# Vector-engine schedule of the edge phase: matching, index building and message work in the mixed loop, with a second buffer for the dump indices

A Trainium2 kernel in raw Bass, reviewed for correctness before it was run.

## The reference

~~~python
import numpy as np
import jax
import jax.numpy as jnp
def _softmax(x, axis=-1):
    return jax.nn.softmax(x, axis=axis)
def _gelu(x):
    return jax.nn.gelu(x, approximate=True)
def _silu(x):
    return jax.nn.silu(x)
def _sigmoid(x):
    return jax.nn.sigmoid(x)
def _layernorm(x, axis=-1, eps=1e-05):
    m = jnp.mean(x, axis=axis, keepdims=True)
    v = jnp.var(x, axis=axis, keepdims=True)
    return (x - m) / jnp.sqrt(v + eps)
def _scatter_add(tgt, idx, src, axis=0):
    return tgt.at[idx].add(src)
def _segment_sum(src, seg, n):
    return jax.ops.segment_sum(src, seg, n)
kernel_name = 'mk_gnn_resnorm_d1_gnn_r64_8cc6f9'
def setup_inputs(seed: int=0):
    np.random.seed(seed)
    _w = jnp.asarray
    def _rec_inputs():
        import jax
        import jax.numpy as jnp
        _gk = jax.random.key(seed)
        x = -0.000202 + 1 * jax.random.normal(jax.random.fold_in(_gk, 1), (100000, 128), jnp.float32)
        src = jax.random.randint(jax.random.fold_in(_gk, 2), (50000,), 0, 100000, jnp.int32)
        dst = jnp.minimum((100000 * jax.random.uniform(jax.random.fold_in(_gk, 3), (50000,)) ** 2.0).astype(jnp.int32), 99999)
        _o = jnp.argsort(dst, stable=True)
        src = src[_o]
        dst = dst[_o]
        edge_attr_20 = -8.62073e-06 + 0.999901 * jax.random.normal(jax.random.fold_in(_gk, 12), (50000, 20), jnp.float32)
        edge_weight = jax.random.uniform(jax.random.fold_in(_gk, 13), (50000,), jnp.float32, 0.0, 0.999999)
        return (x, src, dst, edge_attr_20, edge_weight)
    x, src, dst, edge_attr_20, edge_weight = _rec_inputs()
    def _L0_gnn_setup():
        import jax, jax.numpy as jnp
        import numpy as np
        N_ATOMS = 50000
        N_EDGES = 25000
        N_ATOM_BASIS = 128
        N_RBF = 20
        N_FILTERS = 128
        LOG2 = 0.6931471805599453
        def ssp(x):
            return jax.nn.softplus(x) - LOG2
        key = jax.random.key(seed)
        ks = jax.random.split(key, 16)
        x = jax.random.normal(ks[0], (N_ATOMS, N_ATOM_BASIS), dtype=jnp.float32)
        f_ij = jax.random.normal(ks[1], (N_EDGES, N_RBF), dtype=jnp.float32)
        rcut_ij = jax.random.uniform(ks[2], (N_EDGES,), dtype=jnp.float32)
        idx_i = jnp.sort(jax.random.randint(ks[3], (N_EDGES,), 0, N_ATOMS))
        idx_j = jax.random.randint(ks[4], (N_EDGES,), 0, N_ATOMS)
        s = lambda fi: 1.0 / np.sqrt(fi)
        W_in2f = jax.random.normal(ks[5], (N_ATOM_BASIS, N_FILTERS), dtype=jnp.float32) * s(N_ATOM_BASIS)
        W_f1 = jax.random.normal(ks[6], (N_RBF, N_FILTERS), dtype=jnp.float32) * s(N_RBF)
        b_f1 = jnp.zeros((N_FILTERS,), dtype=jnp.float32)
        W_f2 = jax.random.normal(ks[7], (N_FILTERS, N_FILTERS), dtype=jnp.float32) * s(N_FILTERS)
        b_f2 = jnp.zeros((N_FILTERS,), dtype=jnp.float32)
        W_o1 = jax.random.normal(ks[8], (N_FILTERS, N_ATOM_BASIS), dtype=jnp.float32) * s(N_FILTERS)
        b_o1 = jnp.zeros((N_ATOM_BASIS,), dtype=jnp.float32)
        W_o2 = jax.random.normal(ks[9], (N_ATOM_BASIS, N_ATOM_BASIS), dtype=jnp.float32) * s(N_ATOM_BASIS)
        b_o2 = jnp.zeros((N_ATOM_BASIS,), dtype=jnp.float32)
        return {'x': x, 'f_ij': f_ij, 'rcut_ij': rcut_ij, 'idx_i': idx_i, 'idx_j': idx_j, 'W_in2f': W_in2f, 'W_f1': W_f1, 'b_f1': b_f1, 'W_f2': W_f2, 'b_f2': b_f2, 'W_o1': W_o1, 'b_o1': b_o1, 'W_o2': W_o2, 'b_o2': b_o2}
    _L0_gnn_all = _L0_gnn_setup()
    _L0_gnn_in = {k: v for k, v in _L0_gnn_all.items() if k in ('W_in2f', 'W_f1', 'b_f1', 'W_f2', 'b_f2', 'W_o1', 'b_o1', 'W_o2', 'b_o2')}
    del _L0_gnn_all
    return {'x': x, 'src': src, 'dst': dst, 'edge_attr_20': edge_attr_20, 'edge_weight': edge_weight, 'L0_gnn_W_in2f': _L0_gnn_in['W_in2f'], 'L0_gnn_W_f1': _L0_gnn_in['W_f1'], 'L0_gnn_b_f1': _L0_gnn_in['b_f1'], 'L0_gnn_W_f2': _L0_gnn_in['W_f2'], 'L0_gnn_b_f2': _L0_gnn_in['b_f2'], 'L0_gnn_W_o1': _L0_gnn_in['W_o1'], 'L0_gnn_b_o1': _L0_gnn_in['b_o1'], 'L0_gnn_W_o2': _L0_gnn_in['W_o2'], 'L0_gnn_b_o2': _L0_gnn_in['b_o2']}
def reference(x, src, dst, edge_attr_20, edge_weight, L0_gnn_W_in2f, L0_gnn_W_f1, L0_gnn_b_f1, L0_gnn_W_f2, L0_gnn_b_f2, L0_gnn_W_o1, L0_gnn_b_o1, L0_gnn_W_o2, L0_gnn_b_o2):
    import jax
    import jax.numpy as jnp
    def _L0_gnn_ref(x, f_ij, rcut_ij, idx_i, idx_j, W_in2f, W_f1, b_f1, W_f2, b_f2, W_o1, b_o1, W_o2, b_o2):
        import jax, jax.numpy as jnp
        import numpy as np
        N_ATOMS = 50000
        N_EDGES = 25000
        N_ATOM_BASIS = 128
        N_RBF = 20
        N_FILTERS = 128
        LOG2 = 0.6931471805599453
        def ssp(x):
            return jax.nn.softplus(x) - LOG2
        h = x @ W_in2f
        Wij = ssp(f_ij @ W_f1 + b_f1) @ W_f2 + b_f2
        Wij = Wij * rcut_ij[:, None]
        x_ij = h[idx_j] * Wij
        agg = jax.ops.segment_sum(x_ij, idx_i, num_segments=h.shape[0])
        out = ssp(agg @ W_o1 + b_o1) @ W_o2 + b_o2
        return out
    x = _layernorm(x + _L0_gnn_ref(x, edge_attr_20, edge_weight, src, dst, L0_gnn_W_in2f, L0_gnn_W_f1, L0_gnn_b_f1, L0_gnn_W_f2, L0_gnn_b_f2, L0_gnn_W_o1, L0_gnn_b_o1, L0_gnn_W_o2, L0_gnn_b_o2), axis=-1)
    return x
_drawn_inputs = setup_inputs
def setup_inputs(seed=0):
    import zlib
    import numpy as np
    out = dict(_drawn_inputs(seed))
    spreads = {'L0_gnn_b_f1': (0.0, 0.727),
     'L0_gnn_b_f2': (0.0, 0.336),
     'L0_gnn_b_o1': (0.0, 0.1),
     'L0_gnn_b_o2': (0.0, 0.1)}
    factors = {}
    for name, (base, spread) in spreads.items():
        noise = np.random.default_rng([zlib.crc32(name.encode()), seed]).standard_normal(out[name].shape)
        drawn = base * np.exp(spread * noise) if base else spread * noise
        out[name] = jnp.asarray(drawn.astype(out[name].dtype))
    for name, factor in factors.items():
        out[name] = (out[name] * factor).astype(out[name].dtype)
    return out
~~~

## The kernel before

This version passed the check below.

~~~python
import concourse.bass as bass
from concourse import mybir
from contextlib import ExitStack
def gnn_resnorm_kernel(nc, x, dstT, src, srcT, attrT, weightT, W_in2f, W_f1, b_f1, W_f2, b_f2,
                       W_o1, b_o1, W_o2, b_o2, out):
    f32, bf16, i32 = mybir.dt.float32, mybir.dt.bfloat16, mybir.dt.int32
    ALU = mybir.AluOpType
    ACT = mybir.ActivationFunctionType
    N, F = x.shape
    R, E = attrT.shape
    TE, NTILES = dstT.shape
    T = 4
    GE = T * TE
    NG = E // GE
    U = 4
    V = 8
    V0 = 2
    VS = 4
    NI = NG // U
    LEAD = 12
    NM = NI - LEAD
    assert NI * U == NG and NG * GE == E and NTILES * TE == E and F == 128
    MIX = tuple((j, (2 * j, 2 * j + 1)) for j in range(U))
    LAST_BACKS = NG + V0 - V * (NM - 1)
    RING = (LEAD + 1) * U
    assert V == 2 * U and V % VS == 0 and V0 % 2 == 0 and V0 == len(MIX[0][1]) and 0 < LAST_BACKS <= V
    DUMP = GE
    CN = 12
    Q = CN // 4
    NCH = N // (128 * CN)
    NPP = NCH * CN
    ND = 128 * NPP
    TP, TN = 80, 2
    assert ND + TP * TN == N
    NS = 4
    KN = NCH // NS
    assert Q * NS % 6 == 0
    assert NCH == KN * NS + 1
    LOG2 = 0.6931471805599453
    EPS = 1e-5
    assert N + DUMP < (1 << 24)
    agg_dram = nc.dram_tensor("agg_dram", [N + DUMP, F], f32, kind="Internal").ap()
    ZN = 12
    NZ = (N + DUMP) // (128 * ZN)
    ZREST = N + DUMP - NZ * 128 * ZN
    assert ZREST % ZN == 0 and ZREST // ZN <= 128
    def chunked(a):
        return a[0:ND, :].rearrange("(p c) f -> p (c f)", c=NPP)
    def rest(a):
        return a[ND:N, :].rearrange("(p c) f -> p (c f)", c=TN)
    x_ch, agg_ch, out_ch = chunked(x), chunked(agg_dram), chunked(out)
    def wait(engine, semaphore, count):
        if not isinstance(count, int) or count > 0:
            engine.wait_ge(semaphore, count)
    def after(i, j):
        return (i, j + 1) if j + 1 < U else (i + 1, 0)
    def before(i, j):
        return (i, j - 1) if j > 0 else (i - 1, U - 1)
    ctx = ExitStack()
    with ctx:
        def sb(name, shape, dt=f32):
            return ctx.enter_context(nc.sbuf_tensor(name, shape, dt))
        def sem(name):
            return ctx.enter_context(nc.semaphore(name))
        w_in = sb("w_in", [F, F])
        w_f1 = sb("w_f1", [R, F])
        w_f2 = sb("w_f2", [F, F])
        w_o1 = sb("w_o1", [F, F])
        w_o2 = sb("w_o2", [F, F])
        bf1_col = sb("bf1_col", [F, 1])
        bo1_col = sb("bo1_col", [F, 1])
        bf2_col = sb("bf2_col", [F, 1])
        bo2_row = sb("bo2_row", [1, F])
        cf_col = sb("cf_col", [F, 1])
        c_row = sb("c_row", [1, F])
        c_parts = sb("c_parts", [1, 3, F], bf16)
        c3 = sb("c3", [3, T, F], bf16)
        ones3 = sb("ones3", [3, 128], bf16)
        neg_bf1, neg_bo1 = sb("neg_bf1", [F, 1]), sb("neg_bo1", [F, 1])
        left_f1, left_o1 = sb("left_f1", [F, 1]), sb("left_o1", [F, 1])
        ident = sb("ident", [128, 128])
        zeros = sb("zeros", [128, ZN * F])
        weight = sb("weight", [TE, NTILES])
        src_col = sb("src_col", [TE, NTILES], i32)
        src_f = sb("src_f", [TE, NTILES])
        dump_i = sb("dump_i", [TE, T], i32)
        dump = sb("dump", [TE, T])
        not_after = sb("not_after", [TE, GE])
        dst_all = sb("dst_all", [TE, NTILES], i32)
        dst_idx = [sb(f"dst_idx{j}", [TE, T], i32) for j in range(U)]
        attr = [sb(f"attr{j}", [R, GE]) for j in range(U)]
        xg = [sb(f"xg{j}", [TE, T, F]) for j in range(U)]
        e1 = sb("e1", [F, GE])
        s1 = [sb(f"s1_{k}", [F, GE]) for k in range(2)]
        xt = [sb(f"xt{k}", [F, GE]) for k in range(2)]
        h = sb("h", [F, GE])
        mt = [sb(f"mt{k}", [F, GE]) for k in range(2)]
        msg = sb("msg", [128, RING * T * F])
        src_row = [sb(f"src_row{v}", [128, GE], i32) for v in range(VS)]
        SAME_AT = [TE * t * (t + 1) // 2 for t in range(T + 1)]
        same = [sb(f"same{k}", [TE, SAME_AT[T]]) for k in range(2)]
        rank = [sb(f"rank{k}", [TE, T]) for k in range(2)]
        dumped = sb("dumped", [TE, T])
        agg_idx = [sb(f"agg_idx{v}", [TE, T], i32) for v in range(VS)]
        sums = [sb(f"sums{v}", [TE, T, F]) for v in range(VS)]
        xn, an, rows_out = ([msg[:, n * CN * F:(n + 1) * CN * F].rearrange("p (c f) -> p c f", c=CN)
                         for n in range(a, a + NS)] for a in (0, NS, 2 * NS))
        s2 = [sb(f"s2_{k}", [F, 512]) for k in range(2)]
        e2 = [sb(f"e2_{k}", [F, 512]) for k in range(3)]
        stats = sb("stats", [128, CN, 6])
        dmean = sb("dmean", [128, CN])
        msum = [sb(f"msum{k}", [128, CN]) for k in range(2)]
        m2 = sb("m2", [128, CN])
        var = [sb(f"var{k}", [128, CN]) for k in range(2)]
        rstd0 = [sb(f"rstd0_{k}", [128, CN]) for k in range(2)]
        newton = sb("newton", [128, CN])
        rstd = [sb(f"rstd{k}", [128, CN]) for k in range(2)]
        nmean = [sb(f"nmean{k}", [128, CN]) for k in range(2)]
        bank = [ctx.enter_context(nc.psum_tensor(f"bank{n}", [128, 512], f32)) for n in range(8)]
        z1_ps, xt_ps, h_ps, w_ps, m_ps, sum_ps = bank[0:6]
        c_ps = bank[7]
        z2_ps, y_ps = bank[0:3], bank[3:5]
        weights_in = sem("weights_in")
        edges_in = sem("edges_in")
        c3_in = sem("c3_in")
        dst_in = sem("dst_in")
        src_in = [sem(f"src_in{v}") for v in range(VS)]
        attr_in = [sem(f"attr_in{j}") for j in range(U)]
        xg_in = [sem(f"xg_in{j}") for j in range(U)]
        zeroed = sem("zeroed")
        added = sem("added")
        xn_in = [sem(f"xn_in{s}") for s in range(NS)]
        an_in = [sem(f"an_in{s}") for s in range(NS)]
        out_done = [sem(f"out_done{s}") for s in range(NS)]
        zeros_set = sem("zeros_set")
        pool_consts = sem("pool_consts")
        dve_consts = sem("dve_consts")
        left_ready = sem("left_ready")
        split_step = sem("split_step")
        c_parts_ready = sem("c_parts_ready")
        idx_ready = sem("idx_ready")
        gather_turns = sem("gather_turns")
        add_turns = sem("add_turns")
        z1_ready = sem("z1_ready")
        abs1_ready = sem("abs1_ready")
        e1_ready = sem("e1_ready")
        l1_ready = sem("l1_ready")
        s1_ready = sem("s1_ready")
        xtp_ready = sem("xtp_ready")
        xt_ready = sem("xt_ready")
        hp_ready = sem("hp_ready")
        h_ready = sem("h_ready")
        w_ready = sem("w_ready")
        mt_ready = sem("mt_ready")
        mp_ready = sem("mp_ready")
        msg_ready = sem("msg_ready")
        same_ready = sem("same_ready")
        dumped_ready = sem("dumped_ready")
        agg_idx_ready = sem("agg_idx_ready")
        sump_ready = sem("sump_ready")
        sums_ready = sem("sums_ready")
        z2_ready = sem("z2_ready")
        abs2_ready = sem("abs2_ready")
        e2_ready = sem("e2_ready")
        l2_ready = sem("l2_ready")
        s2_ready = sem("s2_ready")
        y_ready = sem("y_ready")
        xy_ready = sem("xy_ready")
        stats_ready = sem("stats_ready")
        moments_ready = sem("moments_ready")
        square_ready = sem("square_ready")
        newton_turns = sem("newton_turns")
        newton_1_ready = sem("newton_1_ready")
        newton_2_ready = sem("newton_2_ready")
        var_ready = sem("var_ready")
        lnvar_ready = sem("lnvar_ready")
        rough_ready = sem("rough_ready")
        newton_3_ready = sem("newton_3_ready")
        norm_ready = sem("norm_ready")
        rows_ready = sem("rows_ready")
        normalise_turns = sem("normalise_turns")
        N_WEIGHTS = 9
        def batch(k, s, q, back):
            n = Q * s + q - back
            turns = n // (Q * NS)
            n -= turns * Q * NS
            return NS * (k + turns) + n // Q, n // Q, n % Q, Q * NS * (k + turns) + n
        def b_slot(s, q):
            return (Q * s + q) % 2
        def z_slot(s, q):
            return (Q * s + q) % 3
        def real(*at_batch):
            return not isinstance(at_batch[3], int) or at_batch[3] >= 0
        def node_loop(engine, step):
            for s in range(NS):
                for q in range(Q):
                    step(0, s, q)
            with engine.Fori(1, KN) as k:
                for s in range(NS):
                    for q in range(Q):
                        step(k, s, q)
            for q in range(Q):
                step(KN, 0, q)
        LAST = (KN, 0, Q - 1)
        REST = Q * NCH
        RS, RB = 1, REST % 2
        block = ctx.enter_context(nc.Block())
        @block.sync
        def _(sp):
            sp.dma_start(dst_all[:, :], dstT).then_inc(dst_in, 16)
            for j in range(U):
                sp.dma_start(attr[j][:, :], attrT[:, j * GE:(j + 1) * GE]).then_inc(attr_in[j], 16)
            for t, a in ((w_f1, W_f1), (w_in, W_in2f), (w_f2, W_f2), (w_o1, W_o1), (w_o2, W_o2)):
                sp.dma_start(t[:, :], a).then_inc(weights_in, 16)
            sp.dma_start(bf1_col[:, :], b_f1.rearrange("(p a) -> p a", a=1)).then_inc(weights_in, 16)
            sp.dma_start(bo1_col[:, :], b_o1.rearrange("(p a) -> p a", a=1)).then_inc(weights_in, 16)
            sp.dma_start(bf2_col[:, :], b_f2.rearrange("(p a) -> p a", a=1)).then_inc(weights_in, 16)
            sp.dma_start(bo2_row[:, :], b_o2.rearrange("(a n) -> a n", a=1)).then_inc(weights_in, 16)
            sp.dma_start(weight[:, :], weightT).then_inc(edges_in, 16)
            sp.dma_start(src_col[:, :], srcT).then_inc(edges_in, 16)
            for v in range(VS):
                slot = (v + V0) % VS
                sp.dma_start(src_row[slot][:, :], src[v * GE:(v + 1) * GE].partition_broadcast(128)).then_inc(src_in[slot], 16)
            def next_front(i, j):
                sp.wait_ge(z1_ready, U * i + j + 1)
                sp.dma_start(attr[j][:, :], attrT[:, bass.ds((i + 1) * U * GE + j * GE, GE)]).then_inc(attr_in[j], 16)
            def next_back(s, b):
                m = V * s - V0 + b
                sp.wait_ge(same_ready, m + 1)
                sp.dma_start(src_row[b % VS][:, :],
                             src[bass.ds((m + VS) * GE, GE)].partition_broadcast(128)).then_inc(src_in[b % VS], 16)
            zero_ch = agg_dram[0:NZ * 128 * ZN, :].rearrange("(p c) f -> p (c f)", p=128)
            sp.wait_ge(zeros_set, 1)
            sp.dma_start(agg_dram[NZ * 128 * ZN:N + DUMP, :].rearrange("(p c) f -> p (c f)", c=ZN),
                         zeros[0:ZREST // ZN, :]).then_inc(zeroed, 16)
            def zero(n):
                sp.dma_start(zero_ch[:, bass.ds(n * ZN * F, ZN * F)], zeros[:, :]).then_inc(zeroed, 16)
            for n in range(NZ % LEAD):
                zero(n)
            with sp.Fori(0, LEAD) as i:
                for j in range(U):
                    for n in range(j * (NZ // LEAD) // U, (j + 1) * (NZ // LEAD) // U):
                        zero(i * (NZ // LEAD) + NZ % LEAD + n)
                    next_front(i, j)
            sp.wait_ge(c_parts_ready, 1)
            for t in range(T):
                sp.dma_start(c3[:, t, :], c_parts[0:1, :, :]).then_inc(c3_in, 16)
            def both(s, first=False):
                for j, backs in MIX:
                    next_front(LEAD + s, j)
                    for b in backs:
                        if not first or b >= V0:
                            next_back(s, b)
            both(0, first=True)
            with sp.Fori(1, NM - 1) as s:
                both(s)
            for b in range(LAST_BACKS - VS):
                next_back(NM - 1, b)
            def load_x(c, s):
                sp.dma_start(xn[s][:, :, :].rearrange("p c f -> p (c f)"),
                             x_ch[:, bass.ds(c * CN * F, CN * F)]).then_inc(xn_in[s], 16)
            def load_agg(c, s):
                sp.dma_start(an[s][:, :, :].rearrange("p c f -> p (c f)"),
                             agg_ch[:, bass.ds(c * CN * F, CN * F)]).then_inc(an_in[s], 16)
            def store(c, s):
                sp.dma_start(out_ch[:, bass.ds(c * CN * F, CN * F)],
                             rows_out[s][:, :, :].rearrange("p c f -> p (c f)")).then_inc(out_done[s], 16)
            def step(c, s):
                if not isinstance(c, int) or c >= 2:
                    sp.wait_ge(rows_ready, c - 1)
                    store(c - 2, (s - 2) % NS)
                    if not isinstance(c, int) or c + 2 < NCH:
                        load_x(c + 2, (s + 2) % NS)
                sp.wait_ge(z2_ready, Q * (c + 1))
                if not isinstance(c, int) or c + 4 < NCH:
                    load_agg(c + 4, s)
            sp.wait_ge(sump_ready, NG)
            for s in range(2):
                load_x(s, s)
            sp.wait_ge(added, 16 * NTILES)
            for s in range(2):
                load_agg(s, s)
            for s in range(2, NS):
                load_x(s, s)
                load_agg(s, s)
            for s in range(NS):
                step(s, s)
            with sp.Fori(1, KN - 1) as k:
                for s in range(NS):
                    step(NS * k + s, s)
            for s in range(NS):
                step(NS * (KN - 1) + s, s)
                if s == RS:
                    sp.dma_start(an[RS][0:TP, 0:TN, :].rearrange("p c f -> p (c f)"), rest(agg_dram)).then_inc(an_in[RS], 16)
            step(NCH - 1, 0)
            sp.dma_start(xn[RS][0:TP, 0:TN, :].rearrange("p c f -> p (c f)"), rest(x)).then_inc(xn_in[RS], 16)
            sp.wait_ge(rows_ready, NCH - 1)
            store(NCH - 2, (NCH - 2) % NS)
            sp.wait_ge(rows_ready, NCH)
            store(NCH - 1, 0)
            sp.wait_ge(rows_ready, NCH + 1)
            sp.dma_start(rest(out), rows_out[RS][0:TP, 0:TN, :].rearrange("p c f -> p (c f)")).then_inc(out_done[RS], 16)
            for s in range(NS):
                sp.wait_ge(out_done[s], 16 * (KN + (s in (0, RS))))
        @block.gpsimd
        def _(pool):
            def gather(i, j, tiles):
                for t in tiles:
                    pool.indirect_dma_start(
                        out=xg[j][:, t, :], out_offset=None, in_=x,
                        in_offset=bass.IndirectOffsetOnAxis(ap=dst_idx[j][:, t:t + 1], axis=0),
                    ).then_inc(xg_in[j], 16)
            def ready_to_gather(i, j):
                pool.wait_ge(idx_ready, U * i + j + 1)
                wait(pool, xtp_ready, U * (i - 1) + j + 1)
                pool.sem_inc(gather_turns, 1)
            def add(s, b):
                m = V * s - V0 + b
                pool.wait_ge(agg_idx_ready, m + 1)
                pool.wait_ge(sums_ready, m + 1)
                wait(pool, added, 16 * T * m)
                pool.sem_inc(add_turns, 1)
                for t in range(T):
                    pool.indirect_dma_start(
                        out=agg_dram, in_=sums[b % VS][:, t, :], in_offset=None,
                        out_offset=bass.IndirectOffsetOnAxis(ap=agg_idx[b % VS][:, t:t + 1], axis=0),
                        compute_op=ALU.add,
                    ).then_inc(added, 16)
            nc.gpsimd.memset(ident[:, :], 0.0).then_inc(pool_consts, 1)
            nc.gpsimd.memset(not_after[:, :], 1.0).then_inc(pool_consts, 1)
            ready_to_gather(0, 0)
            gather(0, 0, range(T))
            pool.wait_ge(pool_consts, 2)
            pool.affine_select(out=ident[:, :], in_=ident[:, :], compare_op=ALU.not_equal, fill=1.0,
                               base=0, pattern=[[-1, 128]], channel_multiplier=1).then_inc(pool_consts, 1)
            pool.affine_select(out=not_after[:, :], in_=not_after[:, :], compare_op=ALU.is_ge, fill=0.0,
                               base=GE - TE, pattern=[[-1, GE]], channel_multiplier=1).then_inc(pool_consts, 1)
            pool.iota(dump_i[:, :], pattern=[[TE, T]], base=N, channel_multiplier=1).then_inc(pool_consts, 1)
            for j in range(1, U):
                ready_to_gather(0, j)
                gather(0, j, range(T))
            with pool.Fori(1, LEAD + 1) as i:
                for j in range(U):
                    ready_to_gather(i, j)
                    gather(i, j, range(T))
            pool.wait_ge(zeroed, 16 * (NZ + 1))
            pool.sem_inc(add_turns, 1)
            def add_and_gather(s, first=False):
                for b in range(V):
                    if not first or b >= V0:
                        add(s, b)
                    for g in range(b * U * T // V, (b + 1) * U * T // V):
                        if g % T == 0:
                            ready_to_gather(LEAD + s + 1, g // T)
                        gather(LEAD + s + 1, g // T, (g % T,))
            add_and_gather(0, first=True)
            with pool.Fori(1, NM - 1) as s:
                add_and_gather(s)
            for b in range(LAST_BACKS):
                add(NM - 1, b)
            def normalise(c, s, stores, P=128, C=CN):
                r0, nt = rstd0[s % 2][0:P, 0:C], newton[0:P, 0:C]
                pool.wait_ge(rough_ready, c + 1)
                pool.sem_inc(newton_turns, 1)
                nc.gpsimd.tensor_tensor(nt, r0, r0, ALU.mult).then_inc(newton_1_ready, 1)
                nc.gpsimd.tensor_scalar(nmean[s % 2][0:P, 0:C], msum[s % 2][0:P, 0:C], -0.5, None, ALU.mult)
                pool.wait_ge(newton_1_ready, c + 1)
                pool.sem_inc(newton_turns, 1)
                nc.gpsimd.tensor_tensor(nt, nt, var[s % 2][0:P, 0:C], ALU.mult).then_inc(newton_2_ready, 1)
                pool.wait_ge(newton_2_ready, c + 1)
                pool.sem_inc(newton_turns, 1)
                nc.gpsimd.tensor_scalar(nt, nt, -0.5 / F, 1.5, ALU.mult, ALU.add).then_inc(newton_3_ready, 1)
                pool.wait_ge(newton_3_ready, c + 1)
                pool.sem_inc(newton_turns, 1)
                nc.gpsimd.tensor_tensor(rstd[s % 2][0:P, 0:C], nt, r0, ALU.mult).then_inc(norm_ready, 1)
                wait(pool, out_done[s], 16 * stores)
                pool.wait_ge(norm_ready, c + 1)
                pool.sem_inc(normalise_turns, 1)
                for r in range(C):
                    last = nc.gpsimd.tensor_scalar(rows_out[s][0:P, r, :], xn[s][0:P, r, :], nmean[s % 2][0:P, r:r + 1],
                                                   rstd[s % 2][0:P, r:r + 1], ALU.add, ALU.mult)
                last.then_inc(rows_ready, 1)
            for s in range(NS):
                normalise(s, s, 0)
            with pool.Fori(1, KN) as k:
                for s in range(NS):
                    normalise(NS * k + s, s, k)
            normalise(NCH - 1, 0, KN)
            normalise(NCH, RS, KN, TP, TN)
        @block.tensor
        def _(pe):
            pe.wait_ge(weights_in, 16 * N_WEIGHTS)
            pe.wait_ge(dve_consts, 1)
            nc.tensor.matmul(c_ps[:, F:F + 1], w_f2[:, :], left_f1[:, :], start=True, stop=True)
            nc.tensor.matmul(c_ps[0:1, 0:F], left_o1[:, :], w_o2[:, :], start=True, stop=True).then_inc(left_ready, 1)
            pe.wait_ge(pool_consts, 5)
            def filter_in(i, j):
                n = U * i + j
                pe.wait_ge(attr_in[j], 16 * (i + 1))
                wait(pe, s1_ready, n)
                nc.tensor.matmul(z1_ps[:, 0:GE], w_f1[:, :], attr[j][:, :], start=True, stop=True).then_inc(z1_ready, 1)
                pe.wait_ge(xg_in[j], 16 * T * (i + 1))
                wait(pe, xt_ready, n)
                for t in range(T):
                    last = nc.tensor.transpose(xt_ps[:, t * TE:(t + 1) * TE], xg[j][:, t, :], ident[0:TE, 0:TE])
                last.then_inc(xtp_ready, 1)
            def message(i, j):
                n = U * i + j
                pe.wait_ge(xt_ready, n + 1)
                wait(pe, h_ready, n)
                nc.tensor.matmul(h_ps[:, 0:GE], w_in[:, :], xt[j % 2][:, :], start=True, stop=True).then_inc(hp_ready, 1)
                wait(pe, mt_ready, n)
                pe.wait_ge(s1_ready, n + 1)
                nc.tensor.matmul(w_ps[:, 0:GE], w_f2[:, :], s1[j % 2][:, :], start=True, stop=True).then_inc(w_ready, 1)
            def message_out(i, j):
                n = U * i + j
                pe.wait_ge(mt_ready, n + 1)
                wait(pe, msg_ready, n)
                for t in range(T):
                    last = nc.tensor.matmul(m_ps[0:TE, t * F:(t + 1) * F], mt[j % 2][:, t * TE:(t + 1) * TE],
                                            w_o1[:, :], start=True, stop=True)
                last.then_inc(mp_ready, 1)
            def sum_group(s, b):
                m = V * s - V0 + b
                pe.wait_ge(same_ready, m + 1)
                wait(pe, sums_ready, m)
                for t in range(T):
                    for u in range(t, T):
                        last = nc.tensor.matmul(
                            sum_ps[0:TE, t * F:(t + 1) * F],
                            same[b % 2][:, SAME_AT[u] + t * TE:SAME_AT[u] + (t + 1) * TE],
                            msg[0:TE, bass.ds((m % RING) * (T * F) + u * F, F)], start=(u == t), stop=(u == T - 1))
                last.then_inc(sump_ready, 1)
            def front(i, j, first=False, last=False):
                if not last:
                    filter_in(*after(i, j))
                message(i, j)
                if not first:
                    message_out(*before(i, j))
            filter_in(0, 0)
            for j in range(U):
                front(0, j, first=(j == 0))
            with pe.Fori(1, LEAD) as i:
                for j in range(U):
                    front(i, j)
            def both(s, first=False):
                for j, backs in MIX:
                    front(LEAD + s, j)
                    for b in backs:
                        if not first or b >= V0:
                            sum_group(s, b)
            both(0, first=True)
            with pe.Fori(1, NM - 1) as s:
                both(s)
            for j in range(U):
                front(NI - 1, j, last=(j == U - 1))
            message_out(NI - 1, U - 1)
            for b in range(LAST_BACKS):
                sum_group(NM - 1, b)
            pe.wait_ge(sums_ready, NG)
            pe.wait_ge(c3_in, 16 * T)
            def transpose_agg(c, s, q, b, k, P=128, tiles=4):
                pe.wait_ge(an_in[s], 16 * (k + 1))
                wait(pe, s2_ready, b - 2)
                for t in range(tiles):
                    last = nc.tensor.transpose(z2_ps[z_slot(s, q)][:, t * P:(t + 1) * P], an[s][0:P, 4 * q + t, :],
                                               ident[0:P, 0:P])
                last.then_inc(z2_ready, 1)
            def update(c, s, q, b, P=128, tiles=4):
                pe.wait_ge(s2_ready, b + 1)
                wait(pe, xy_ready, b - 1)
                p = b_slot(s, q)
                nc.tensor.matmul(y_ps[p][0:P, 0:tiles * F], ones3[:, 0:P], c3[:, 0:tiles, :].rearrange("p t f -> p (t f)"),
                                 start=True, stop=False, skip_group_check=True)
                for t in range(tiles):
                    last = nc.tensor.matmul(y_ps[p][0:P, t * F:(t + 1) * F], s2[p][:, t * P:(t + 1) * P], w_o2[:, :],
                                            start=False, stop=(t == tiles - 1), skip_group_check=True)
                last.then_inc(y_ready, 1)
            def step(k, s, q):
                transpose_agg(*batch(k, s, q, 0), k)
                if real(*batch(k, s, q, 2)):
                    update(*batch(k, s, q, 2))
            node_loop(pe, step)
            the_rest = (NCH, RS, 0, REST)
            transpose_agg(*the_rest, KN, TP, TN)
            update(*batch(*LAST, 1))
            update(*batch(*LAST, 0))
            update(*the_rest, TP, TN)
        @block.scalar
        def _(act):
            act.preload_act_table_set("natural_log_exp_and_others")
            act.wait_ge(weights_in, 16 * N_WEIGHTS)
            def abs1(i, j):
                n = U * i + j
                act.wait_ge(z1_ready, n + 1)
                wait(act, s1_ready, n)
                nc.scalar.activation(e1[:, :], z1_ps[:, 0:GE], ACT.Abs, bias=bf1_col[:, :]).then_inc(abs1_ready, 1)
            def exp1(i, j):
                act.wait_ge(abs1_ready, U * i + j + 1)
                nc.scalar.activation(e1[:, :], e1[:, :], ACT.Exp, scale=-1.0).then_inc(e1_ready, 1)
            def copy_xt(i, j):
                n = U * i + j
                act.wait_ge(xtp_ready, n + 1)
                wait(act, hp_ready, n - 1)
                nc.scalar.activation(xt[j % 2][:, :], xt_ps[:, 0:GE], ACT.Copy).then_inc(xt_ready, 1)
            def copy_h(i, j):
                n = U * i + j
                act.wait_ge(hp_ready, n + 1)
                wait(act, mt_ready, n)
                nc.scalar.activation(h[:, :], h_ps[:, 0:GE], ACT.Copy).then_inc(h_ready, 1)
            def ln1(i, j):
                act.wait_ge(e1_ready, U * i + j + 1)
                nc.scalar.activation(e1[:, :], e1[:, :], ACT.Ln, bias=1.0).then_inc(l1_ready, 1)
            def copy_sums(s, b):
                m = V * s - V0 + b
                act.wait_ge(sump_ready, m + 1)
                wait(act, added, 16 * T * (m - VS + 1))
                nc.scalar.activation(sums[b % VS][:, :, :].rearrange("p t f -> p (t f)"), sum_ps[0:TE, :],
                                     ACT.Copy).then_inc(sums_ready, 1)
            def front(i, j):
                abs1(*after(i, j))
                exp1(*after(i, j))
                copy_xt(*after(i, j))
                ln1(*after(i, j))
                copy_h(i, j)
            def both(s, first=False):
                for j, backs in MIX:
                    front(LEAD + s, j)
                    for b in backs:
                        if not first or b >= V0:
                            copy_sums(s, b)
            abs1(0, 0)
            exp1(0, 0)
            copy_xt(0, 0)
            ln1(0, 0)
            for j in range(U):
                front(0, j)
            with act.Fori(1, LEAD) as i:
                for j in range(U):
                    front(i, j)
            both(0, first=True)
            with act.Fori(1, NM - 1) as s:
                both(s)
            for j in range(U - 1):
                front(NI - 1, j)
            copy_h(NI - 1, U - 1)
            for b in range(LAST_BACKS):
                copy_sums(NM - 1, b)
            def abs2(c, s, q, b, W=512):
                z = z_slot(s, q)
                act.wait_ge(z2_ready, b + 1)
                wait(act, s2_ready, b - 2)
                nc.scalar.activation(e2[z][:, 0:W], z2_ps[z][:, 0:W], ACT.Abs, bias=bo1_col[:, :]).then_inc(abs2_ready, 1)
            def exp2(c, s, q, b, W=512):
                z = z_slot(s, q)
                act.wait_ge(abs2_ready, b + 1)
                nc.scalar.activation(e2[z][:, 0:W], e2[z][:, 0:W], ACT.Exp, scale=-1.0).then_inc(e2_ready, 1)
            def ln2(c, s, q, b, W=512):
                z = z_slot(s, q)
                act.wait_ge(e2_ready, b + 1)
                nc.scalar.activation(e2[z][:, 0:W], e2[z][:, 0:W], ACT.Ln, bias=1.0).then_inc(l2_ready, 1)
            def rough_rstd(c, s, P=128, C=CN):
                r0 = rstd0[s % 2][0:P, 0:C]
                act.wait_ge(var_ready, c + 1)
                nc.scalar.activation(r0, var[s % 2][0:P, 0:C], ACT.Ln, scale=1.0 / F).then_inc(lnvar_ready, 1)
                act.wait_ge(lnvar_ready, c + 1)
                nc.scalar.activation(r0, r0, ACT.Exp, scale=-0.5).then_inc(rough_ready, 1)
            def step(k, s, q):
                for stage, back in ((abs2, 0), (ln2, 1), (exp2, 0)):
                    if real(*batch(k, s, q, back)):
                        stage(*batch(k, s, q, back))
                c, cs, cq, b = batch(k, s, q, 4)
                if cq == Q - 1 and real(c, cs, cq, b):
                    rough_rstd(c, cs)
            node_loop(act, step)
            the_rest = (NCH, RS, 0, REST)
            abs2(*the_rest, TP * TN)
            ln2(*batch(*LAST, 0))
            exp2(*the_rest, TP * TN)
            rough_rstd(NCH - 2, NS - 1)
            ln2(*the_rest, TP * TN)
            rough_rstd(NCH - 1, 0)
            rough_rstd(NCH, RS, TP, TN)
        @block.vector
        def _(dve):
            dve.wait_ge(dst_in, 16)
            for j in range(U):
                nc.vector.tensor_copy(dst_idx[j][:, :], dst_all[:, j * T:(j + 1) * T]).then_inc(idx_ready, 1)
            nc.vector.memset(zeros[:, :], 0.0).then_inc(zeros_set, 1)
            nc.vector.memset(ones3[:, :], 1.0)
            dve.wait_ge(weights_in, 16 * N_WEIGHTS)
            nc.vector.tensor_scalar(neg_bf1[:, :], bf1_col[:, :], -1.0, None, ALU.mult)
            nc.vector.tensor_scalar(neg_bo1[:, :], bo1_col[:, :], -1.0, None, ALU.mult)
            nc.vector.tensor_scalar(left_f1[:, :], bf1_col[:, :], -LOG2, None, ALU.add)
            nc.vector.tensor_scalar(left_o1[:, :], bo1_col[:, :], -LOG2, None, ALU.add).then_inc(dve_consts, 1)
            dve.wait_ge(left_ready, 1)
            nc.vector.tensor_tensor(cf_col[:, :], c_ps[:, F:F + 1], bf2_col[:, :], ALU.add).then_inc(dve_consts, 1)
            nc.vector.tensor_tensor(c_row[:, :], c_ps[0:1, 0:F], bo2_row[:, :], ALU.add).then_inc(split_step, 1)
            for part in range(3):
                dve.wait_ge(split_step, 1 + 2 * part)
                nc.vector.tensor_copy(c_parts[:, part, :], c_row[:, :]).then_inc(
                    c_parts_ready if part == 2 else split_step, 1)
                if part < 2:
                    dve.wait_ge(split_step, 2 + 2 * part)
                    nc.vector.tensor_tensor(c_row[:, :], c_row[:, :], c_parts[:, part, :],
                                            ALU.subtract).then_inc(split_step, 1)
            dve.wait_ge(edges_in, 16 * 2)
            nc.vector.tensor_copy(src_f[:, :], src_col[:, :]).then_inc(dve_consts, 1)
            dve.wait_ge(pool_consts, 5)
            nc.vector.tensor_copy(dump[:, :], dump_i[:, :]).then_inc(dve_consts, 1)
            dve.wait_ge(dve_consts, 4)
            def next_indices(i, j):
                dve.wait_ge(xg_in[j], 16 * T * (i + 1))
                nc.vector.tensor_copy(dst_idx[j][:, :], dst_all[:, bass.ds(T * (U * i + U + j), T)]).then_inc(idx_ready, 1)
            def softplus1(i, j):
                n = U * i + j
                dve.wait_ge(l1_ready, n + 1)
                wait(dve, w_ready, n - 1)
                nc.vector.scalar_tensor_tensor(s1[j % 2][:, :], z1_ps[:, 0:GE], neg_bf1[:, :], e1[:, :],
                                               ALU.max, ALU.add).then_inc(s1_ready, 1)
            def message(i, j):
                n = U * i + j
                dve.wait_ge(h_ready, n + 1)
                dve.wait_ge(w_ready, n + 1)
                wait(dve, mp_ready, n - 1)
                nc.vector.scalar_tensor_tensor(mt[j % 2][:, :], w_ps[:, 0:GE], cf_col[:, :], h[:, :],
                                               ALU.add, ALU.mult).then_inc(mt_ready, 1)
            def weigh(i, j):
                n = U * i + j
                dve.wait_ge(mp_ready, n + 1)
                for t in range(T):
                    last = nc.vector.tensor_scalar(
                        msg[0:TE, bass.ds((n % RING) * (T * F) + t * F, F)], m_ps[0:TE, t * F:(t + 1) * F],
                        weight[:, bass.ds(T * n + t, 1)], None, ALU.mult)
                last.then_inc(msg_ready, 1)
            def mark(s, b):
                m = V * s - V0 + b
                dve.wait_ge(src_in[b % VS], 16 * (V // VS * s + (b - V0) // VS + 1))
                wait(dve, sump_ready, m - 1)
                for u in range(T):
                    last = nc.vector.scalar_tensor_tensor(
                        same[b % 2][:, SAME_AT[u]:SAME_AT[u + 1]], src_row[b % VS][0:TE, 0:TE * (u + 1)],
                        src_f[:, bass.ds(T * m + u, 1)], not_after[:, GE - TE * (u + 1):GE],
                        ALU.is_equal, ALU.mult, accum_out=rank[b % 2][:, u:u + 1])
                last.then_inc(same_ready, 1)
            def index(s, b):
                m = V * s - V0 + b
                dve.wait_ge(same_ready, m + 1)
                nc.vector.scalar_tensor_tensor(dumped[:, :], rank[b % 2][:, :], 1.5, dump[:, :],
                                               ALU.is_gt, ALU.mult).then_inc(dumped_ready, 1)
                dve.wait_ge(dumped_ready, m + 1)
                wait(dve, added, 16 * T * (m - VS + 1))
                nc.vector.tensor_tensor(agg_idx[b % VS][:, :], dumped[:, :], src_f[:, bass.ds(T * m, T)],
                                        ALU.max).then_inc(agg_idx_ready, 1)
            def front(i, j, first=False):
                next_indices(i, j)
                softplus1(*after(i, j))
                message(i, j)
                if not first:
                    weigh(*before(i, j))
            def both(s, first=False):
                for j, backs in MIX:
                    front(LEAD + s, j)
                    for b in backs:
                        if not first or b >= V0:
                            mark(s, b)
                            index(s, b)
            softplus1(0, 0)
            for j in range(U):
                front(0, j, first=(j == 0))
            with dve.Fori(1, LEAD) as i:
                for j in range(U):
                    front(i, j)
            both(0, first=True)
            with dve.Fori(1, NM - 1) as s:
                both(s)
            for j in range(U):
                if j < U - 1:
                    softplus1(NI - 1, j + 1)
                message(NI - 1, j)
                weigh(*before(NI - 1, j))
            weigh(NI - 1, U - 1)
            for b in range(LAST_BACKS):
                mark(NM - 1, b)
                index(NM - 1, b)
            def softplus2(c, s, q, b, W=512):
                p, z = b_slot(s, q), z_slot(s, q)
                dve.wait_ge(l2_ready, b + 1)
                wait(dve, y_ready, b - 1)
                nc.vector.scalar_tensor_tensor(s2[p][:, 0:W], z2_ps[z][:, 0:W], neg_bo1[:, :], e2[z][:, 0:W],
                                               ALU.max, ALU.add).then_inc(s2_ready, 1)
            def residual(c, s, q, b, loads, P=128, tiles=4):
                rows = xn[s][0:P, 4 * q:4 * q + tiles, :]
                if q == 0:
                    dve.wait_ge(xn_in[s], 16 * loads)
                dve.wait_ge(y_ready, b + 1)
                nc.vector.tensor_tensor(rows, y_ps[b_slot(s, q)][0:P, 0:tiles * F].rearrange("p (t f) -> p t f", t=tiles),
                                        rows, ALU.add).then_inc(xy_ready, 1)
            def statistics(c, s, q, b, P=128, tiles=4):
                dve.wait_ge(xy_ready, b + 1)
                for r in range(4 * q, 4 * q + tiles):
                    last = nc.vector.bn_stats(stats[0:P, r, :], xn[s][0:P, r, :])
                last.then_inc(stats_ready, 1)
            def moments(c, s, P=128, C=CN):
                mean_e, m2_e, mean_o, m2_o = (stats[0:P, 0:C, m] for m in (1, 2, 4, 5))
                dve.wait_ge(stats_ready, Q * (c + 1) if P == 128 else REST + 1)
                wait(dve, norm_ready, c - 1)
                nc.vector.tensor_tensor(dmean[0:P, 0:C], mean_e, mean_o, ALU.subtract)
                nc.vector.tensor_tensor(msum[s % 2][0:P, 0:C], mean_e, mean_o, ALU.add)
                nc.vector.scalar_tensor_tensor(m2[0:P, 0:C], m2_e, F * EPS, m2_o, ALU.add, ALU.add).then_inc(moments_ready, 1)
            def square_dmean(c, s, P=128, C=CN):
                dve.wait_ge(moments_ready, c + 1)
                nc.vector.tensor_tensor(dmean[0:P, 0:C], dmean[0:P, 0:C], dmean[0:P, 0:C], ALU.mult).then_inc(square_ready, 1)
            def variance(c, s, P=128, C=CN):
                dve.wait_ge(square_ready, c + 1)
                nc.vector.scalar_tensor_tensor(var[s % 2][0:P, 0:C], dmean[0:P, 0:C], F / 4.0, m2[0:P, 0:C],
                                               ALU.mult, ALU.add).then_inc(var_ready, 1)
            def chunk_work(k, s, q, parts):
                for back, part in parts:
                    c, cs, cq, b = batch(k, s, q, back)
                    if cq == Q - 1 and real(c, cs, cq, b):
                        part(c, cs)
            def step(k, s, q):
                if real(*batch(k, s, q, 1)):
                    softplus2(*batch(k, s, q, 1))
                chunk_work(k, s, q, ((3, moments),))
                if real(*batch(k, s, q, 2)):
                    turn = k if Q * s + q >= 2 else k - 1
                    residual(*batch(k, s, q, 2), turn + 1)
                chunk_work(k, s, q, ((3, square_dmean),))
                if real(*batch(k, s, q, 2)):
                    statistics(*batch(k, s, q, 2))
                chunk_work(k, s, q, ((3, variance),))
            node_loop(dve, step)
            the_rest, last = (NCH, RS, 0, REST), (NCH - 1, 0)
            softplus2(*batch(*LAST, 0))
            residual(*batch(*LAST, 1), KN + 1)
            statistics(*batch(*LAST, 1))
            softplus2(*the_rest, TP * TN)
            residual(*batch(*LAST, 0), KN + 1)
            statistics(*batch(*LAST, 0))
            for part in (moments, square_dmean, variance):
                part(*last)
            residual(*the_rest, KN + 1, TP, TN)
            statistics(*the_rest, TP, TN)
            for part in (moments, square_dmean, variance):
                part(NCH, RS, TP, TN)
def kernel(x, src, dst, edge_attr_20, edge_weight, L0_gnn_W_in2f, L0_gnn_W_f1, L0_gnn_b_f1, L0_gnn_W_f2,
           L0_gnn_b_f2, L0_gnn_W_o1, L0_gnn_b_o1, L0_gnn_W_o2, L0_gnn_b_o2):
    import numpy as _np
    import concourse.bacc as _bacc
    from concourse import mybir as _mybir
    from concourse.bass_utils import run_bass_kernel_spmd as _run
    TILE = 125
    def tiled(a):
        return _np.ascontiguousarray(_np.asarray(a).reshape(-1, TILE).T)
    arrays = {
        "x": x, "dstT": tiled(dst), "src": src, "srcT": tiled(src),
        "attrT": _np.asarray(edge_attr_20).T, "weightT": tiled(edge_weight),
        "W_in2f": L0_gnn_W_in2f, "W_f1": L0_gnn_W_f1, "b_f1": L0_gnn_b_f1, "W_f2": L0_gnn_W_f2,
        "b_f2": L0_gnn_b_f2, "W_o1": L0_gnn_W_o1, "b_o1": L0_gnn_b_o1, "W_o2": L0_gnn_W_o2, "b_o2": L0_gnn_b_o2,
    }
    arrays = {k: _np.ascontiguousarray(v) for k, v in arrays.items()}
    nc = _bacc.Bacc("TRN2", target_bir_lowering=False, num_devices=1)
    args = [nc.dram_tensor(k, a.shape, _mybir.dt.from_np(a.dtype), kind="ExternalInput").ap()
            for k, a in arrays.items()]
    out = nc.dram_tensor("out", arrays["x"].shape, _mybir.dt.float32, kind="ExternalOutput").ap()
    gnn_resnorm_kernel(nc, *args, out)
    r = _run(nc, [arrays], core_ids=[0])
    return r.results[0]["out"]
~~~

## The change

In the mixed loop the Vector engine now runs both `mark` steps of a turn ahead of that turn's `front`, and both `index` steps after it. TensorE then finds its `same` matrices ready when it reaches `sum_group`, and the wait between `mark` and `index` is hidden behind the front's work. Because two `index` steps now run back to back, `dumped` becomes a pair of buffers chosen by `b % 2`.

~~~diff
--- before.py
+++ after.py
@@ -99,9 +99,9 @@
         src_row = [sb(f"src_row{v}", [128, GE], i32) for v in range(VS)]
         SAME_AT = [TE * t * (t + 1) // 2 for t in range(T + 1)]
         same = [sb(f"same{k}", [TE, SAME_AT[T]]) for k in range(2)]
         rank = [sb(f"rank{k}", [TE, T]) for k in range(2)]
-        dumped = sb("dumped", [TE, T])
+        dumped = [sb(f"dumped{k}", [TE, T]) for k in range(2)]
         agg_idx = [sb(f"agg_idx{v}", [TE, T], i32) for v in range(VS)]
         sums = [sb(f"sums{v}", [TE, T, F]) for v in range(VS)]
         xn, an, rows_out = ([msg[:, n * CN * F:(n + 1) * CN * F].rearrange("p (c f) -> p c f", c=CN)
                          for n in range(a, a + NS)] for a in (0, NS, 2 * NS))
@@ -645,13 +645,13 @@
                 last.then_inc(same_ready, 1)
             def index(s, b):
                 m = V * s - V0 + b
                 dve.wait_ge(same_ready, m + 1)
-                nc.vector.scalar_tensor_tensor(dumped[:, :], rank[b % 2][:, :], 1.5, dump[:, :],
+                nc.vector.scalar_tensor_tensor(dumped[b % 2][:, :], rank[b % 2][:, :], 1.5, dump[:, :],
                                                ALU.is_gt, ALU.mult).then_inc(dumped_ready, 1)
                 dve.wait_ge(dumped_ready, m + 1)
                 wait(dve, added, 16 * T * (m - VS + 1))
-                nc.vector.tensor_tensor(agg_idx[b % VS][:, :], dumped[:, :], src_f[:, bass.ds(T * m, T)],
+                nc.vector.tensor_tensor(agg_idx[b % VS][:, :], dumped[b % 2][:, :], src_f[:, bass.ds(T * m, T)],
                                         ALU.max).then_inc(agg_idx_ready, 1)
             def front(i, j, first=False):
                 next_indices(i, j)
                 softplus1(*after(i, j))
@@ -659,13 +659,14 @@
                 if not first:
                     weigh(*before(i, j))
             def both(s, first=False):
                 for j, backs in MIX:
+                    backs = [b for b in backs if not first or b >= V0]
+                    for b in backs:
+                        mark(s, b)
                     front(LEAD + s, j)
                     for b in backs:
-                        if not first or b >= V0:
-                            mark(s, b)
-                            index(s, b)
+                        index(s, b)
             softplus1(0, 0)
             for j in range(U):
                 front(0, j, first=(j == 0))
             with dve.Fori(1, LEAD) as i:
~~~

## The check

The check is the build for the chip, then a run in the instruction-level simulator with its race detector on. The run must end, and the outputs must be finite and agree with the reference within bounds. The ways it can end:

A. it passes
B. a data race: two accesses to the same memory (SBUF, PSUM or DRAM) that nothing orders, a PSUM bank conflict among them
C. a semaphore race: a wait that different increments can meet, or an increment or clear that is not ordered with a wait and can change what the wait sees
D. deadlock or hang: instructions wait on each other for ever, whether the build finds the cycle, the simulator stops, or the run times out
E. NaN or inf turns up in an output or on the way
F. wrong values: finite, but they differ from the reference by more than the check allows
G. a read of memory that was never written or still holds another tile's data, or an access out of bounds
H. the build refuses the kernel: no space, an operand or instruction that the hardware rules do not allow, or a check of the builder such as low-precision accumulation
I. the chip stops the program with an error

## The review, before the run

Numbers: GE = 500, NG = 100, NI = 25, LEAD = 12, NM = 13, RING = 52, LAST_BACKS = 6. In `both(s)`, turn j handles groups m = 8s-2+2j and m+1. Its front weighs message n = 47+4s+j.

**msg, read after write (least trusted place).** `sum_group` never waits on `msg_ready` for its own group. The largest group of a turn is 8s+2j-1.
- Before the change, `mark` followed the turn's own `weigh`. Now it follows only the previous turn's, which wrote message 46+4s+j. The condition 8s+2j-1 <= 46+4s+j reduces to 4s+j <= 47.
- The loop ends at s = 11, j = 3, which gives exactly 47: group 93, with message 93 the last one weighed. The slack is zero but the order holds.
- TensorE also has its own order. `front(23, 3)` runs `message_out(23, 2)`, whose `wait(pe, msg_ready, n)` with n = 94 covers messages 0..93 before `sum_group` reads 93.
- Groups 94..99 are in the tail, which is unchanged.

**msg, write after read.** `weigh` itself waits only on `mp_ready`; the `sump_ready` waits inside `mark` also cover the reuse of a ring slot. Message 47+4s+j overwrites group 4s+j-5. The marks now precede the weigh and have waited for `sump_ready` >= 8s+2j-2. The cover grows.

**same.** `mark` of group m waits `wait(dve, sump_ready, m - 1)`, so `sum_group(m-2)` has finished reading that half. The parity of b equals that of m.

**rank.** Two values are now live across the front, in two buffers. `index(m)` reads `rank[b % 2]` and then waits `dumped_ready` >= m+1, so the read is over before `mark(m+2)` writes it.

**dumped.** Consecutive `index` calls use different halves. The reuse by m+2 comes after `dve.wait_ge(same_ready, m + 3)`, met by a later instruction of the same in-order engine. The read after write keeps its `dumped_ready` wait. All uses of the old name were converted.

**agg_idx and sums.** The `added` >= 64(m-3) wait is unchanged and frees the slot of m-4.

**src_row.** SP refills a slot only after `same_ready` >= m+1. The first marks are m = 0 and 1 at j = 1, since j = 0 filters to an empty list. The `src_in` formula gives 16·(2s+1) for b = 2 and 16·2s for b = 0, matching the loads of those slots.

**Deadlock.** The new edge is that DVE `front(i, j)` now waits for `sum_group(m-1)`.
- That sum follows TensorE `front(i, j-1)`, which needs `s1_ready` and `mt_ready` from DVE fronts up to j-1, all issued.
- It also needs `sums_ready` >= m-1, hence ACT `copy_sums(m-2)`. That follows ACT `front(i, j-1)`, whose needs are `softplus1(i, j-1)` and `message(i, j-2)`, both done.
- `copy_sums(m-2)` needs `add(m-6)` complete. The Pool gathers ahead of that add depend on `next_indices` from a whole iteration earlier.
- The marks' source rows come from `next_back(m-4)` and `next_back(m-3)`, queued behind `next_front` for turn j-2. Its `z1_ready` is already met.
- `index(m+1)` needs `add(m-3)`. The gathers before that add need fronts only up to j-2.

No cycle appears.

**Semaphores.** Every `same_ready`, `dumped_ready` and `agg_idx_ready` increment still comes from DVE, once per group in rising order. Totals stay 100. The first mixed turn, the loop s = 1..11 and the tail from m = 94 join without a gap or repeat.

**PSUM.** The handshakes on `z1_ps`, `w_ps`, `h_ps`, `m_ps` and `sum_ps` are untouched, and `mark` and `index` touch no PSUM.

**Space and build.** One more 16-byte row per partition on roughly 197 KB, below the about 208 KiB that the Trainium skill's SBUF page calls usable. Dynamic offsets are the same expressions; only some register lifetimes may grow.

**Numerics.** The arithmetic and the edge order are identical.

Chances: A 93%, B 3%, C 0.5%, D 1.5%, E 0.3%, F 0.7%, G 0.3%, H 0.6%, I 0.1%.

Forecast: A.

## The result

The version passed the check.

## An earlier try

An earlier version of this change failed with a data race:

~~~text
RaceCondition: Single-core race (core 0)
WRITE(dumped) without proper synchronization with prior op READ(dumped) which is DVE instruction #376, but this WRITE is only synchronized with DVE instructions through #375.
Prior Instruction I-3940 : DVE TensorTensor wait:S[dumped_ready]>=1 out=[dt.int32@agg_idx2_set:[[4, 125], [1, 4]]] in=[dt.float32@dumped_set:[[4, 125], [1, 4]], dt.float32@src_f_set:[[400, 125], [1, 4]]] op=AluOpType.max  update:S[agg_idx_ready]++1
Current Instruction I-3942 : DVE TensorScalarPtr wait:S[same_ready]>=2 out=[dt.float32@dumped_set:[[4, 125], [1, 4]]] in=[dt.float32@rank1_set:[[4, 125], [1, 4]], 1.5, dt.float32@dump_set:[[4, 125], [1, 4]]] op0=AluOpType.is_gt reverse0=False op1=AluOpType.mult reverse1=False apply_transpose=False is_tensor_scalar_addr=False is_scalar_tensor_tensor=True is_tensor_tensor_scan=False negate_second_output=False  update:S[dumped_ready]++1
~~~

From that version to this one:

~~~diff
--- before.py
+++ after.py
@@ -100,7 +100,7 @@
         SAME_AT = [TE * t * (t + 1) // 2 for t in range(T + 1)]
         same = [sb(f"same{k}", [TE, SAME_AT[T]]) for k in range(2)]
         rank = [sb(f"rank{k}", [TE, T]) for k in range(2)]
-        dumped = sb("dumped", [TE, T])
+        dumped = [sb(f"dumped{k}", [TE, T]) for k in range(2)]
         agg_idx = [sb(f"agg_idx{v}", [TE, T], i32) for v in range(VS)]
         sums = [sb(f"sums{v}", [TE, T, F]) for v in range(VS)]
         xn, an, rows_out = ([msg[:, n * CN * F:(n + 1) * CN * F].rearrange("p (c f) -> p c f", c=CN)
@@ -646,11 +646,11 @@
             def index(s, b):
                 m = V * s - V0 + b
                 dve.wait_ge(same_ready, m + 1)
-                nc.vector.scalar_tensor_tensor(dumped[:, :], rank[b % 2][:, :], 1.5, dump[:, :],
+                nc.vector.scalar_tensor_tensor(dumped[b % 2][:, :], rank[b % 2][:, :], 1.5, dump[:, :],
                                                ALU.is_gt, ALU.mult).then_inc(dumped_ready, 1)
                 dve.wait_ge(dumped_ready, m + 1)
                 wait(dve, added, 16 * T * (m - VS + 1))
-                nc.vector.tensor_tensor(agg_idx[b % VS][:, :], dumped[:, :], src_f[:, bass.ds(T * m, T)],
+                nc.vector.tensor_tensor(agg_idx[b % VS][:, :], dumped[b % 2][:, :], src_f[:, bass.ds(T * m, T)],
                                         ALU.max).then_inc(agg_idx_ready, 1)
             def front(i, j, first=False):
                 next_indices(i, j)
~~~

## Which parts matter

Each of these was run through the same check:

- the change without its part at lines 103 to 103 (from `dumped = sb("dumped", [TE, T])`) of the kernel before: was refused by the build ("IndexError: too many indices for AP: access pattern is 1-dimensional, but 2 were indexed /   line 584, in gnn_resnorm_kernel: @block.vector /   line 675, in _: both(0, first=True)")

## Why

**`dumped`, decided by the earlier try.** With one `dumped`, the checker stopped at a pair that can be placed exactly.
- The reader waits `dumped_ready` >= 1 and writes `agg_idx2`, so it is the `tensor_tensor` of group m = 0 (s = 0, b = 2).
- The writer waits `same_ready` >= 2 and reads `rank1`, so it is the first instruction of `index` for m = 1 (b = 3), in the same turn.
- Both marks of that turn now precede the front, so `dve.wait_ge(same_ready, m + 1)` is met by work issued before the read. It says nothing about the read.
- The last DVE completion the engine had observed was the one behind `dumped_ready` >= 1, which precedes the read. The message says so: ordered "only … through #375", while the read is #376.

In the kernel before, `mark` of m+1 stood between the two `index` steps. Its `same_ready` increment came from an instruction issued after the read, so that wait also covered the read. Moving the marks removed this cover.

**Why two buffers are enough.** `dumped[b % 2]` is next written two groups later. By then `index(m+1)` has run `dve.wait_ge(dumped_ready, m + 1)`, which for that group asks for m+2. That increment comes from an instruction issued after group m's read. In the mixed loop `mark(m+2)` also follows, and the wait in `index(m+2)` for its `same_ready` increment covers the read again. The earlier try and this version differ only in the pairing of `dumped`, and one raced while the other passed.

**`rank` and `same`.** Two groups are live across the front, in two halves each. `index(m)` waits `dumped_ready` >= m+1, so its read of `rank` has ended before `mark(m+2)`. `wait(dve, sump_ready, m - 1)` frees the `same` half that group m-2 used. A third mark ahead of the front would reuse a `rank` half not yet read (not run).

**`msg`.** The turn's later group is 8s+2j-1. TensorE's `message_out` in the same turn waits `msg_ready` >= 47+4s+j, so messages up to 46+4s+j are written. The loop needs 4s+j <= 47 and reaches exactly 47 at s = 11, j = 3. This is TensorE's own wait, so the order does not depend on `mark` coming after `weigh`. On reuse, message 47+4s+j overwrites group 4s+j-5. From the first turn with marks on, the `sump_ready` wait of those marks already covers that group.

**Deadlock.** In DVE order, the marks of turn j now stand before `front` j. They wait for sums of turn j-1, which stand in TensorE order after `front` j-1. That front needs `s1_ready`, `mt_ready` and `msg_ready` from DVE fronts already issued, so no cycle closes through these three; the review traces the waits on ACT, Pool and the loads. The run ended, which agrees.

**First trip.** `backs` is filtered once for both loops. Without the filter, s = 0, b = 0 would give m = -2 (not run).

**The part left out.** Restoring the single declaration gave an IndexError at build, because `dumped[b % 2][:, :]` then indexes one tensor twice. It shows only that declaration and uses go together; the evidence on the race is the earlier try.

Nothing shown settles whether the new order is faster.

## On a chip

The pass leaves the speed of the new order open: no timing is shown. The Trainium skill's page on VectorE perf modes reports stale values in same-engine reads after writes with no semaphore between, which a semaphore, one intervening op or forced strict ordering each removed, and the code waits on `same_ready` and `dumped_ready` before each such read in `index`. The reuse of `rank` is covered by the reading instruction's own `dumped_ready` increment. The reuse of `dumped` rests on a later Vector instruction's increment implying that earlier ones have finished, which the simulator's checker accepts; no chip run is shown.

## The review in hindsight

The forecast was right. The step that decided it was the `dumped` paragraph: it saw that consecutive `index` calls use different halves. It tied the reuse by m+2 to a `same_ready` wait "met by a later instruction of the same in-order engine". That is the property the earlier try lacked, since there the `same_ready` wait was met by an instruction ahead of the read.

The review could have named the nearer cover as well, the `dumped_ready` wait inside `index(m+1)`, which holds even without the marks in between. It did not say why one buffer sufficed in the kernel before, though that explains the second buffer.

The `msg` arithmetic is correct. Ranking `msg` as the least trusted place was cautious: TensorE's own `msg_ready` wait, which the review quotes, gives the same bound for every turn. The place the earlier try broke was `dumped`. The space figure of roughly 197 KB was stated without a count; the build accepted it.

## What to carry to other kernels

When instructions of one engine are reordered, list every buffer whose reuse was ordered only because something else stood in between. For each write that follows a compute instruction's read, look for a wait that can be met only by an increment of the last reading instruction itself, of a later instruction on the reader's own engine (not of a DMA or of a sequencer-only nop or `sem_inc`), or of an instruction that another engine issued after waiting for one of these; where reader and writer share an engine, an explicit drain between them serves too. Where the last reader is a DMA, look for a wait for that DMA's own full count. A wait met by earlier work does not cover that read, even on the same engine. When two steps that share a scratch tile become neighbours, give the tile a second buffer or add such a wait, then recheck the reuse distance.
